# A change to a kernel

A Trainium2 kernel in raw Bass. Each change is traced through the code before it is run; then its result is given, and at the end why.

## The inputs

From the reference program:

~~~python
kernel_name = 'mk_lm_tower_d2_tok_ids768_r4_8aaa90'
~~~

The reference program's inputs, by name, type and shape:

~~~text
x: int32 [8, 512]
L0_tok_wte: float32 [50257, 192]
L0_tok_W_proj: float32 [512, 192]
L0_tok_ln_w: float32 [192]
L0_tok_ln_b: float32 [192]
L0_tok_W_val: float32 [512, 192]
L0_tok_W_out: float32 [192, 512]
L0_tok_trace0: float32 [8, 64, 64]
L0_attn_W_qkv: float32 [192, 576]
L0_attn_W_proj: float32 [192, 192]
L0_attn_b_proj: float32 [192]
L0_attn_proj_mat: float32 [44, 16]
L0_ffn_phi: float32 [192, 64, 1]
L0_ffn_scale: float32 [1]
L0_ffn_w1: float32 [64, 192, 768]
L0_ffn_b1: float32 [64, 768]
L0_ffn_w2: float32 [64, 768, 192]
L0_ffn_b2: float32 [64, 192]
L1_attn_w_qkv: float32 [192, 576]
L1_attn_b_qkv: float32 [576]
L1_attn_w_proj: float32 [192, 192]
L1_attn_b_proj: float32 [192]
L1_ffn_ln1_g: float32 [192]
L1_ffn_ln1_b: float32 [192]
L1_ffn_qkv_w: float32 [192, 576]
L1_ffn_qkv_b: float32 [576]
L1_ffn_proj_w: float32 [192, 192]
L1_ffn_proj_b: float32 [192]
L1_ffn_ln2_g: float32 [192]
L1_ffn_ln2_b: float32 [192]
L1_ffn_gate_w: float32 [192, 8]
L1_ffn_w1: float32 [8, 192, 768]
L1_ffn_b1: float32 [8, 768]
L1_ffn_w2: float32 [8, 768, 192]
L1_ffn_b2: float32 [8, 192]
~~~

## The kernel

This version passes the check below. Parts that the changes do not touch are left out, as marked.

~~~python
import concourse.bass as bass
from concourse import mybir
F32 = mybir.dt.float32
BF16 = mybir.dt.bfloat16
I32 = mybir.dt.int32
U32 = mybir.dt.uint32
ALU = mybir.AluOpType
ACT = mybir.ActivationFunctionType
AX = mybir.AxisListType
RED = bass.bass_isa.ReduceOp
P = 128
B, S, D = 8, 512, 192
# ... lines 13 to 18 left out
NG, HG = 3, 4
# ... lines 20 to 102 left out
    def wait(self, eng, b, k):
        eng.wait_ge(self.sem, b * self.per + (k + self.credit))
# ... lines 105 to 117 left out
    m.ps = nc.alloc_psum_tensor("ps", [P, 8, 512], F32).ap()
# ... lines 119 to 151 left out
    ps = m.ps
# ... lines 153 to 368 left out
def linear_attention(nc, m, io):
# ... lines 370 to 386 left out
    ps, xts = m.ps, io.la_xt
# ... lines 388 to 445 left out
    def products(pe, b, j, t, kind, free, done):
        free.wait(pe, b, t - 1)
        for at, w, bank, to in ((0, D + FH, 0, 0), (D + FH, FH, 1, D)):
            for c in range(NC):
                ins = pe.matmul(ps[:, 2 * (t % 2) + bank, to:to + w], XTs[j][:, c, t * P:(t + 1) * P],
# ... lines 451 to 550 left out
    with nc.Block(no_gpsimd_drain=True) as block:
# ... lines 552 to 578 left out
        def _(v):
# ... lines 580 to 597 left out
            def batch(b, j, behind, ahead=True):
# ... lines 599 to 604 left out
                if behind:
# ... lines 606 to 614 left out
        def _(pe):
# ... lines 616 to 625 left out
            def batch(b, i, j, behind):
# ... lines 627 to 633 left out
                if behind:
# ... lines 635 to 660 left out
    with nc.Block(no_gpsimd_drain=True) as block:
# ... lines 662 to 672 left out
        def _(v):
# ... lines 674 to 704 left out
            def batch(b, behind):
# ... lines 706 to 708 left out
                if behind:
                    normalise(b - 1, 0)
                chain(b, link, 2)
                if behind:
                    normalise(b - 1, 1)
                chain(b, link, 3)
                if behind:
# ... lines 716 to 740 left out
        def _(pe):
# ... lines 742 to 763 left out
            def project(b):
                ot.wait(pe, b, 2)
                for t in range(T):
                    to = ps[:, 6 + t // 2, t % 2 * D:(t % 2 + 1) * D]
                    pe.matmul(to, OT[:, 0, t * P:(t + 1) * P], Wp[:, 0, :], start=True, stop=False)
                    ins = pe.matmul(to, OT[0:D - P + 1, 1, t * P:(t + 1) * P], Wp[0:D - P + 1, 1, :],
                                    start=False, stop=True)
                ins.then_inc(pr.sem, 1)
            def batch(b, i, j, behind):
# ... lines 773 to 775 left out
                if behind:
# ... lines 777 to 779 left out
                if behind:
# ... lines 781 to 784 left out
                if behind:
                    project(b - 1)
# ... lines 787 to 794 left out
            project(B - 1)
# ... lines 796 to 803 left out
def soft_moe(nc, m, io):
# ... lines 805 to 825 left out
    ps = m.ps
# ... lines 827 to 871 left out
    xb, xt, xc, lg, lc, ln, dt, dn, dnc, cx, cc, ct, ctc, xs, xsc = (S1(n) for n in (
        "rows_normed", "rows_turned", "rows_turned_copied", "logits_turned", "logits_copied", "logits",
# ... lines 874 to 884 left out
    with nc.Block(no_gpsimd_drain=True) as block:
# ... lines 886 to 927 left out
        def _(act):
# ... lines 929 to 933 left out
            def logits(b, j):
                mx.wait(act, b, 1)
                ln.wait(act, b, -1)
                act.activation(LT[j], ps[0:NE, 4 * j + 2, :], ACT.Copy).then_inc(lc.sem, 1)
                dn.wait(act, b, -1)
                act.activation(DT[j], ps[0:NE, 4 * j + 2, :], ACT.Exp, bias=mt[j], accum_out=rt[j]).then_inc(ex.sem, 1)
# ... lines 940 to 945 left out
            side_by_side(act, (turned, logits, combine, store))
        @block.tensor
        def _(pe):
# ... lines 949 to 959 left out
            def logits(b, j):
                xc.wait(pe, b, 1)
                xsc.wait(pe, b, -1)
                for c in range(NC):
                    ins = pe.matmul(ps[0:NE, 4 * j + 2, :], phi[:, c, :], XT[j][:, c, :],
                                    start=(c == 0), stop=(c == NC - 1))
                ins.then_inc(lg.sem, 1)
# ... lines 967 to 995 left out
            side_by_side(pe, (turn, logits, turn_logits, turn_dispatch, slots, turn_combine))
# ... lines 997 to 1134 left out
def quantised_attention(nc, m, io):
# ... lines 1136 to 1138 left out
    half = lambda a: a.rearrange("p b g s -> p b (g s)").bitcast(BF16)[:, :, NG * S:2 * NG * S].rearrange(
        "p b (g s) -> p b g s", g=NG)
# ... lines 1141 to 1145 left out
    after = g2.at
# ... lines 1147 to 1155 left out
    ps = m.ps
# ... lines 1157 to 1398 left out
    with nc.Block(no_gpsimd_drain=True) as block:
# ... lines 1400 to 1443 left out
        def _(act):
# ... lines 1445 to 1447 left out
            for b in range(B):
                for n in range(N1):
                    h, u = n // 2, n % 2
                    nbs.wait(act, b, n + 1)
                    for t in (2 * u, 2 * u + 1):
                        bank = ps[:, 2 * (n % 4) + t % 2, :]
                        ins = act.activation(bank, bank, ACT.Exp, bias=nb[n % 4][:, t % 2:t % 2 + 1],
# ... lines 1455 to 1679 left out
def routed_attention(nc, m, io):
# ... lines 1681 to 1687 left out
    MB, before, allb = gx(P, [T + 1, NX], BF16), gx(P, [P], BF16), gx(P, [P], BF16)
# ... lines 1689 to 1706 left out
    ps, ra = m.ps, m.wk[1]
# ... lines 1708 to 1772 left out
    with nc.Block(no_gpsimd_drain=True) as block:
# ... lines 1774 to 1798 left out
        def _(act):
# ... lines 1800 to 1803 left out
            with act.Fori(0, B) as b:
# ... lines 1805 to 1811 left out
                for s in range(2 * NC):
# ... lines 1813 to 1816 left out
                    bank = ps[0:DC, (6, 7, 4, 5)[s], :]
                    act.activation(QK[k][:, c, :], bank, ACT.Copy)
                    act.activation(PT[k][0][:, c, :], bank, ACT.Copy).then_inc(qc.sem, 1)
# ... lines 1820 to 1929 left out
    os_, sh, ot, pr, xx = S1("out_copied", NG), S1("sums_placed", NG), S1("out_normalised"), \
# ... lines 1931 to 1934 left out
    gv, gr, xa, gt, gc, lp, lc, mk, rk, po = SG("var"), SG("rstd"), SG("rows_normed"), SG("rows_turned", 2), \
        SG("rows_turned_copied", 2), SG("logits"), SG("logits_copied"), SG("masks"), SG("ranks"), SG("places")
# ... lines 1937 to 1944 left out
    with nc.Block(no_gpsimd_drain=True) as block:
# ... lines 1946 to 1965 left out
                sp.dma_start(xd[bass.ds(at, TR)], xd[NX * PART * TR:(NX * PART + 1) * TR]).then_inc(m.padded, 16)
                if n % 2 == 0:
                    load_weights(sp, io, m, n // 2)
        @block.tensor
        def _(pe):
            for s in (st, av, pr):
                s.start(pe)
            pe.wait_ge(s_c, 5)
            turned = ps[0:3 * NH, 0:4, :].bitcast(BF16)
            for b in range(B):
                for t in range(T):
                    at = b % 2 * S + t * P
                    ins = pe.transpose(turned[:, b // 2, at:at + P],
                                       BP[:, b * T + t, :, :].rearrange("p k h -> p (k h)"), m.identb)
                if b in (1, 3, B - 1):
                    ins.then_inc(s_bt, 1)
            pe.wait_ge(s_b0, 1)
            pe.wait_ge(s_bc, 2)
            def scores(b, j, e):
                g, c = e // 2 // T, e // 2 % T
                ex.wait(pe, b, e - 2)
                for q in range(2):
                    h = HG * g + 2 * (e % 2) + q
                    ins = pe.matmul(ps[:, 2 * (e % 3) + q, :], ST_[j][1][0:KR + 3, h, c * P:(c + 1) * P],
                                    ST_[j][0][0:KR + 3, h, :], start=True, stop=True)
                ins.then_inc(st.sem, 1)
            def project(b, j, half):
                if half == 0:
                    ot.wait(pe, b, 1)
                else:
                    xx.wait(pe, b, 1)
                for t in range(2):
                    for g in range(NG):
                        q = (2 * half + t) * P
                        ins = pe.matmul(ps[:, 6 + j, t * D:(t + 1) * D], OT[:, g, q:q + P], Wp[:, g, :],
                                        start=(g == 0), stop=(g == NG - 1))
                ins.then_inc(pr.sem, 1)
            def turn_rows(p, c, bank):
                for t in range(T):
                    ins = pe.transpose(ps[0:DC, bank, t * P:(t + 1) * P],
                                       XA[p % 2][:, t, HEAD + c * DC:HEAD + (c + 1) * DC], m.ident)
                ins.then_inc(gt.sem, 1)
            def logits(p, bank):
                gc.wait(pe, p, 2)
                for t in range(T):
                    for c in range(NC):
                        ins = pe.matmul(ps[:, bank, t * NX:(t + 1) * NX], XT2[:, c, t * P:(t + 1) * P], gw[:, c, :],
                                        start=(c == 0), stop=(c == NC - 1))
                ins.then_inc(lp.sem, 1)
            def ranks(p, bank):
                mk.wait(pe, p, 1)
                masks = MB.rearrange("p t x -> p (t x)")
                pe.matmul(ps[:, bank, RANK:RANK + (T + 1) * NX], before, masks, start=True, stop=False)
                for u in range(T):
                    ins = pe.matmul(ps[:, bank, RANK + (u + 1) * NX:RANK + (T + 1) * NX], allb, masks[:, 0:(T - u) * NX],
                                    start=False, stop=(u == T - 1))
                ins.then_inc(rk.sem, 1)
            def batch(b, j, behind, ahead=True):
                for n in range(NS):
                    g, c = n // T, n % T
                    if n + 1 < NS:
                        scores(b, j, 2 * n + 2)
                        scores(b, j, 2 * n + 3)
                    elif ahead:
                        pe.wait_ge(sl[1 - j], 16 * NL2 * ((b + 1) // 2 + 1))
                        scores(b + 1, 1 - j, 0)
                        scores(b + 1, 1 - j, 1)
                    ex.wait(pe, b, 2 * n + 2)
                    if c == 0:
                        if g == 2:
                            os_.wait(pe, b, 1)
                        elif g == 0:
                            os_.wait(pe, b, -1)
                            if b > 1:
                                lc.wait(pe, b - 2, 1)
                        else:
                            xx.wait(pe, b, 0)
                    for c_, q in [(c, q) for q in range(HG)]:
                        h = HG * g + q
                        ins = pe.matmul(ps[32 * q:32 * q + 32, 6 + (j + g) % 2, :],
# ... lines 2046 to 2055 stand in the diff
                        turn_rows(b - 1, 0, 7 - j)
                    if behind and n == 9:
                        gc.wait(pe, b - 1, 1)
                        turn_rows(b - 1, 1, 7 - j)
                    if behind and n == 11:
                        logits(b - 1, 7 - j)
            pe.wait_ge(sl[0], 16 * NL2)
            scores(0, 0, 0)
# ... lines 2064 to 2071 stand in the diff
            turn_rows(B - 1, 0, 0)
            turn_rows(B - 1, 1, 2)
            logits(B - 1, 4)
            ranks(B - 1, 5)
        @block.scalar
        def _(act):
            ex.start(act)
            act.wait_ge(s_bt, 3)
            act.activation(BT[:, B // 2:B, :].rearrange("p (u b) s -> p u (b s)", u=2),
                           ps[0:3 * NH, 2:4, :].bitcast(BF16), ACT.Copy).then_inc(s_bc, 1)
            def turned_copy(p, c, bank):
                gt.wait(act, p, c + 1)
                lp.wait(act, p, 0)
                act.activation(XT2[:, c, :], ps[0:DC, bank, :], ACT.Identity, bias=gb2[:, 1, c:c + 1],
                               scale=gb2[:, 0, c:c + 1]).then_inc(gc.sem, 1)
            for b in range(B):
                for e in range(2 * NS):
                    st.wait(act, b, e + 1)
                    av.wait(act, b, e // 2 - 1)
                    act.activation(PF[e // 2 % 2][:, 2 * (e % 2):2 * (e % 2) + 2, :],
                                   ps[:, 2 * (e % 3):2 * (e % 3) + 2, :], ACT.Exp, scale=HD ** -0.5
                                   ).then_inc(ex.sem, 1)
                    if b and e in (19, 21):
                        turned_copy(b - 1, e // 2 - 9, 7 - b % 2)
            turned_copy(B - 1, 0, 0)
            turned_copy(B - 1, 1, 2)
            act.wait_ge(s_d, 1)
            act.activation(d, d, ACT.Exp).then_inc(s_e, 1)
        @block.vector
        def _(v):
            for s in (os_, ot, xx):
                s.start(v)
            shift = Link(v, s_c)
            for k in range(3):
                shift(v.tensor_copy(BP[:, :, k, :], M))
                if k < 2:
                    shift(v.tensor_tensor(M, M, BP[:, :, k, :], ALU.subtract))
            for u, done in enumerate((s_b0, s_bc)):
                v.wait_ge(s_bt, u + 1)
                v.tensor_copy(BT[:, 2 * u:2 * u + 2, :].rearrange("p b s -> p (b s)"),
                              ps[0:3 * NH, u, :].bitcast(BF16)).then_inc(done, 1)
            chain, gate = Link(v, s_l3), Link(v, s_gl)
# ... lines 2114 to 2125 stand in the diff
                gate(ins)
            def constants(p):
                ln_constants(v, gate, m.ST[:, p, :, :], wk2[0], wk2[1], mean2, var2)
                v.tensor_scalar(var2, var2, 1.0 / D, EPS, ALU.mult, ALU.add).then_inc(gv.sem, 1)
            def norm(p):
                gr.wait(v, p, 1)
                if p > 1:
                    v.wait_ge(s_sc[1], 16 * T * (p - 1))
                for t in range(T):
# ... lines 2135 to 2142 stand in the diff
            def best_two(p):
                lc.wait(v, p, 1)
                for t in range(T):
                    ins = v.max(VM[:, p * T + t, :], LG[:, t, :])
                gate(ins)
                for t in range(T):
                    ins = v.max_index(IX[:, t, :], VM[:, p * T + t, :], LG[:, t, :])
                gate(ins)
                gate(v.tensor_copy(IF, IX[:, :, 0:2].rearrange("p t k -> p k t")))
# ... lines 2152 to 2162 stand in the diff
                gate(v.tensor_reduce(IF, OH, AX.X, ALU.add))
                if p > 1:
                    v.wait_ge(s_sc[1], 16 * T * (p - 1))
                v.tensor_copy(POS[p % 2], IF).then_inc(po.sem, 1)
            for b in range(B):
                j, rows = b % 2, X[b % 2]
                for t in range(T):
                    chain(v.tensor_scalar(rows[:, t, :], m.H[:, b, t, :], m.mean[:, b, t:t + 1], m.rstd[:, b, t:t + 1],
                                          ALU.subtract, ALU.mult))
                chain(v.tensor_tensor(rows, rows, bp[:, None, :].to_broadcast([P, T, D]), ALU.add))
                if b:
                    add_projection(b - 1)
                    constants(b - 1)
                for g in range(NG):
                    if b and g == 1:
                        norm(b - 1)
                    if b and g == 2:
                        logits(b - 1, 7 - j)
                    av.wait(v, b, T * (g + 1))
                    v.tensor_copy(OS[:, g, :], ps[:, 6 + (j + g) % 2, :]).then_inc(os_.sem, 1)
                    os_.wait(v, b, g + 1)
                    v.tensor_scalar(spare, OS[:, g, 0:1], 1.0, None, ALU.mult)
                    chain(v.stream_shuffle(OT[:, g, :], OS[:, g, :], mask=[HD + n % HD for n in range(32)]))
                    chain(v.reciprocal(OT[:, g, :], OT[:, g, :]))
                    ins = v.tensor_tensor(OT[:, g, :], OT[:, g, :], OS[:, g, :], ALU.mult)
                ins.then_inc(ot.sem, 1)
                if b:
                    best_two(b - 1)
            add_projection(B - 1)
            constants(B - 1)
# ... lines 2193 to 2199 stand in the diff
            gate(v.tensor_scalar(CI, CI, 8, None, ALU.logical_shift_right))
            gate(v.tensor_copy(NTE, CI))
            x, y, step = NTE, EA, 1
            while step < NX:
                v.tensor_copy(y[:, 0:step], x[:, 0:step])
                gate(v.tensor_tensor(y[:, step:NX], x[:, step:NX], x[:, 0:NX - step], ALU.add))
                x, y, step = y, (EB if y is EA else EA), 2 * step
            passed = CMP2
            gate(v.tensor_tensor(passed, ioT[:, :, None].to_broadcast([P, NTILE, NX]),
                                 x[:, None, :].to_broadcast([P, NTILE, NX]), ALU.is_ge))
            gate(v.tensor_reduce(TF, passed, AX.X, ALU.add))
            v.tensor_scalar(m.TE, TF, NX - 1.0, None, ALU.min)
            gate(v.tensor_tensor(passed, passed, NTE[:, None, :].to_broadcast([P, NTILE, NX]), ALU.mult))
            gate(v.tensor_reduce(TG, passed, AX.X, ALU.add))
            gate(v.tensor_tensor(TG, ioT, TG, ALU.subtract))
            gate(v.scalar_tensor_tensor(out=TG, in0=TF, scalar=float(PART), in1=TG, op0=ALU.mult, op1=ALU.add))
            v.tensor_scalar(m.TID, TG, float(NX * PART), None, ALU.min).then_inc(s_te, 1)
            v.tensor_tensor(d, VM[:, :, 1], VM[:, :, 0], ALU.subtract).then_inc(s_d, 1)
            v.wait_ge(s_e, 1)
            gate(v.tensor_scalar(m.GT[:, :, 1], d, 1.0, None, ALU.add))
            gate(v.reciprocal(m.GT[:, :, 0], m.GT[:, :, 1]))
            gate(v.tensor_tensor(m.GT[:, :, 1], m.GT[:, :, 0], d, ALU.mult))
        @block.gpsimd
        def _(pool):
            def rstd(p):
                gv.wait(pool, p, 1)
                pool.tensor_tensor(rstd2, var2, half2, ALU.pow).then_inc(gr.sem, 1)
            def scale(p):
                gt.wait(pool, p, 2)
                pool.tensor_tensor(XA[p % 2][:, :, HEAD:RW], XA[p % 2][:, :, HEAD:RW],
                                   lg_[:, None, :].to_broadcast([P, T, D]), ALU.mult).then_inc(s_gb, 1)
                pool.wait_ge(s_gb, 2 * p + 1)
                pool.tensor_tensor(XA[p % 2][:, :, HEAD:RW], XA[p % 2][:, :, HEAD:RW],
                                   lb_[:, None, :].to_broadcast([P, T, D]), ALU.add).then_inc(s_gb, 1)
            def send(p, k):
                pool.iota(to_row[p % 2], [[1, T]], base=k * NT * P + p * S, channel_multiplier=T).then_inc(s_ir, 1)
                pool.wait_ge(s_ir, 2 * p + k + 1)
                pool.wait_ge(s_gb, 2 * p + 2)
                po.wait(pool, p, 1)
                for t in range(T):
                    pool.indirect_dma_start(xd, bass.IndirectOffsetOnAxis(ap=POS[p % 2][:, k, t:t + 1], axis=0),
                                            XA[p % 2][:, t, :], None).then_inc(s_sc[k], 16)
            rstd(0)
            scale(0)
            for p in range(B):
                send(p, 0)
                if p + 1 < B:
                    rstd(p + 1)
                pool.wait_ge(s_sc[0], 16 * T * (p + 1))
                send(p, 1)
                if p + 1 < B:
                    scale(p + 1)
            pool.wait_ge(s_sc[1], 16 * T * B)
def load_weights(sp, io, m, n):
    x = sp.value_load(m.TE[0:1, n:n + 1], min_val=0, max_val=NX - 1)
    sp.dma_start(m.WR[n % NW], io.re_w[bass.ds(x, 1)].rearrange("o p w -> (o p) w")).then_inc(m.wl[n % NW], 16)
def routed_experts(nc, m, io):
    ps, GT, WR, wl = m.ps, m.GT, m.WR, m.wl
    xd, yd = io.routed_in, io.routed_out
    sem = lambda name: SEMS.new(nc, name)
    w = Cut(m.arena, E_AT, END)
    two = lambda shape: [w(P, shape) for _ in range(2)]
    XM, XT, HT, YM = two([2, HEAD + 2 * P]), two([2, TR]), two([KH, TR]), two([2, D])
    back = [w(P, [2], I32) for _ in range(4)]
    xm = [sem(f"re_rows_loaded{j}") for j in range(2)]
    m.ym = [nc.alloc_semaphore(f"re_rows_stored{j}") for j in range(2)]
    S2 = lambda n, per=1: Signal(nc, f"re_t_{n}", per, 2 * per)
    xt, xc, hp, gl, yp, yc, yf = S2("rows_turned"), S2("rows_turned_copied"), S2("hidden", 3), S2("gelu", 3), \
        S2("out"), S2("out_copied"), S2("out_buffer_free")
    xd_t = xd.rearrange("(n p h) d -> n p h d", p=P, h=2)
    unit = lambda k: ps[:, 1 + k, 0:TR]
    with nc.Block(no_gpsimd_drain=True) as block:
        @block.sync
        def _(sp):
            def load_rows(n):
                at = sp.value_load(m.TID[0:1, n:n + 1], min_val=0, max_val=NX * PART)
                rows = xd_t[bass.ds(at, 1)].rearrange("o p h d -> (o p) h d")
                xc.wait(sp, n, -1)
                sp.dma_start(XM[n % 2][:, :, 0:RW], rows).then_inc(xm[n % 2], 16)
                sp.dma_start(XM[n % 2][:, :, RW:HEAD + 2 * P], rows[:, :, HEAD + P:RW]).then_inc(xm[n % 2], 16)
# ... lines 2280 to 2467 left out
~~~

## The check

Each version is built for the chip and then run in the instruction-level simulator with its race detector on. The run must end, and the outputs must be finite and agree with the reference within bounds. A version can fail by a data race, a semaphore race, a deadlock, NaN or inf, wrong values, a read of memory that it has not written, or a refusal by the build. The simulator fills memory that was never written with NaN and refuses most reads of bytes that still belong to an earlier tile. The race detector takes semaphore waits and drains, with what follows from them, as order. Queue order serves between TensorE's matmuls and transposes, except in the row-tile case below; on another engine it does not order a compute instruction's write after an earlier compute instruction's read, whatever the distance. It also counts as data races, when nothing orders them, two engines on one PSUM bank and 32-partition quadrant, reads included; two matmuls from different row tiles of one tiling mode into one bank and quadrant; and two Pool instructions in which different Q7 cores both read or both write the same 16 partitions, the cores being counted from each operand's start partition. A wait on an engine's compute instruction covers its earlier compute instructions. Most reads of SBUF or PSUM bytes last written under another tensor's name are refused, padding included.

## Change 1, to the kernel above

~~~diff
--- before.py
+++ after.py
@@ -2046,10 +2046,10 @@
                                         VT[:, b, c_, h, :], PF[n % 2][:, q, :],
                                         start=(c == 0), stop=(c == T - 1))
                     ins.then_inc(av.sem, 1)
-                    if b > 1 and n == 1:
+                    if b > 1 and n == 3:
                         ranks(b - 2, 7 - j)
-                    if behind and n in (1, 3):
-                        project(b - 1, 1 - j, n // 2)
+                    if behind and n in (2, 3):
+                        project(b - 1, 1 - j, n - 2)
                     if behind and n == 8:
                         xa.wait(pe, b - 1, 1)
                         os_.wait(pe, b, 2)
@@ -2064,8 +2064,8 @@
             scores(0, 0, 1)
             for b in range(B):
                 batch(b, b % 2, b > 0, b + 1 < B)
+            project(B - 1, 1, 0)
             ranks(B - 2, 7)
-            project(B - 1, 1, 0)
             project(B - 1, 1, 1)
             ex.wait(pe, B - 1, 2 * NS)
             xa.wait(pe, B - 1, 1)
@@ -2114,12 +2114,14 @@
             def add_projection(b):
                 rows = X[b % 2]
                 for half in range(2):
+                    if half and b:
+                        read_ranks(b - 1, 6 + b % 2)
                     pr.wait(v, b, half + 1)
-                    if half == 0 and b:
-                        places(b - 1, 6 + b % 2)
                     v.tensor_tensor(rows[:, 2 * half:2 * half + 2, :],
                                     ps[:, 6 + b % 2, 0:2 * D].rearrange("p (t d) -> p t d", t=2),
                                     rows[:, 2 * half:2 * half + 2, :], ALU.add).then_inc(xx.sem, 1)
+                if b:
+                    places(b - 1)
                 xx.wait(v, b, 2)
                 for t in range(T):
                     ins = v.bn_stats(m.ST[:, b, t, :], rows[:, t, :])
@@ -2135,8 +2137,8 @@
                     ins = v.tensor_scalar(XA[p % 2][:, t, HEAD:RW], X[p % 2][:, t, :], mean2[:, t:t + 1],
                                           rstd2[:, t:t + 1], ALU.subtract, ALU.mult)
                 ins.then_inc(xa.sem, 1)
+            def logits(p, bank):
                 v.tensor_tensor(m.H[:, p, :, :], m.H[:, p, :, :], X[p % 2], ALU.add)
-            def logits(p, bank):
                 lp.wait(v, p, 1)
                 v.tensor_scalar(LG, ps[:, bank, 0:T * NX].rearrange("p (t n) -> p t n", t=T), 1.0, None, ALU.mult
                                 ).then_inc(lc.sem, 1)
@@ -2152,11 +2154,12 @@
                 gate(v.tensor_tensor(OH, io8[:, None, None, :].to_broadcast([P, 2, T, NX]),
                                      IF[:, :, :, None].to_broadcast([P, 2, T, NX]), ALU.is_equal))
                 v.tensor_tensor(MB[:, 0:T, :], OH[:, 0, :, :], OH[:, 1, :, :], ALU.add).then_inc(mk.sem, 1)
-            def places(p, bank):
+            def read_ranks(p, bank):
                 rk.wait(v, p, 1)
                 ranks = ps[:, bank, RANK:RANK + (T + 1) * NX].rearrange("p (t x) -> p t x", x=NX)
                 gate(v.tensor_tensor(RK, ranks[:, 0:T, :], row0[:, None, :].to_broadcast([P, T, NX]), ALU.add))
                 gate(v.tensor_tensor(row0, ranks[:, T, :], row0, ALU.add))
+            def places(p):
                 for k in range(2):
                     ins = v.tensor_tensor(OH[:, k, :, :], OH[:, k, :, :], RK, ALU.mult)
                 gate(ins)
@@ -2193,7 +2196,8 @@
             norm(B - 1)
             logits(B - 1, 4)
             best_two(B - 1)
-            places(B - 1, 5)
+            read_ranks(B - 1, 5)
+            places(B - 1)
             v.tensor_copy(m.PADS, row0)
             gate(v.tensor_tensor(row0, row0, part0, ALU.subtract))
             gate(v.tensor_scalar(CI, row0, TR - 1.0, None, ALU.add))
~~~

### Trace

1. Hunks in order.
- PE batch: `ranks(b - 2, 7 - j)` moves from n == 1 to n == 3. `project(b - 1, 1 - j, …)` moves from n in (1, 3) to n in (2, 3), with halves n - 2 = 0, 1. This touches bank 7 - j and semaphores mk, rk, ot, xx, pr.
- PE tail: `project(B - 1, 1, 0)` now stands before `ranks(B - 2, 7)`. Both use bank 7.
- `add_projection`: the rank read moves from between `pr.wait(v, b, 1)` and the first add to just before `pr.wait(v, b, 2)`. The remainder of `places` follows both adds.
- `norm`/`logits`: the m.H add moves from `norm` into `logits`, ahead of `lp.wait`.
- `places` is split into `read_ranks(p, bank)` and `places(p)`.
- Vector tail: `read_ranks(B - 1, 5)` then `places(B - 1)`.

2. Banks. Scores use `2 * (e % 3) + q`, which is banks 0 to 5. Attention output uses `6 + (j + g) % 2`: for j = 0 that is 6, 7, 6. `project(b - 1, 1 - j, …)` writes `ps[:, 6 + j, …]` with its own j equal to 1 - j, so bank 7 - j, columns 0 to 383. Ranks write columns from RANK in the same bank 7 - j. The value of RANK is not printed, but the bank is the same. All of these outputs cover 128 partitions, so all four quadrants are shared.

3. First trips. At b = 0 nothing is behind. At b = 1, j = 1: project(0, 0, 0) at n = 2 into bank 6, and project(0, 0, 1) at n = 3 after `xx.wait(pe, b, 1)`, that is, after the first add of batch 0. `b > 1` is false, so there are no ranks, and on the Vector side `if half and b` is false. The two matmul groups and the adds alternate through pr and xx. At g == 1 (n = 4) attention output enters bank 6 after `xx.wait(pe, b, 0)`, which asks for both adds of batch 0. This trip is ordered.

4. Trip b = 2, j = 0, bank 7. PE order is:
- n = 2: scores 6 and 7, AV into bank 6, then project(1, 1, 0) into bank 7, pr first increment.
- n = 3: scores 8 and 9, `ex.wait(pe, b, 8)`, AV into bank 6, then `ranks(0, 7)` into bank 7 after `mk.wait(pe, 0, 1)`.
- then project(1, 1, 1) after `xx.wait(pe, 1, 1)`.
Vector order in add_projection(1): `pr.wait(v, 1, 1)`, add half 0 reading `ps[:, 7, 0:2 * D]` with an xx increment, then `read_ranks(0, 7)` after rk, then `pr.wait(v, 1, 2)`, and add half 1.

5. Question: is the half-0 add's read of bank 7 ordered against `ranks(0, 7)` writing bank 7? The add needs only pr's first increment, which comes before ranks on PE. For the other direction PE needs a wait that implies the add has finished. The mk increment comes from `best_two(0)`, which Vector runs at the end of trip 1, before add_projection(1). The ex waits come from ScalarE, whose loop waits on st and av only (turned copies come at e 19 and 21). The os_ wait of this batch comes at g == 2, and `xx.wait(pe, 1, 1)` is issued after ranks. Nothing closes it: TensorE writes and VectorE reads one bank × quadrant unordered. As the Trainium skill's PSUM page says, disjoint columns do not help, since collisions go by bank and quadrant.

6. Second question: is read_ranks ordered against project half 1? Vector runs `rk.wait(v, 0, 1)` and then reads bank 7 in two tensor_tensor instructions. PE after ranks waits only for `xx.wait(pe, 1, 1)`, which the half-0 add, already before read_ranks, satisfies. PE then writes bank 7 columns 0 to 383. The guard `pr.wait(v, b, half + 1)` comes after the rank read. This pair is also unordered. In the old code ranks preceded project half 0, and the read came after pr's first increment and before the first xx, so it was closed on both sides.

7. Middle trip b = 5, j = 1: ranks(3, 6) against the half-0 add of batch 4 in bank 6, with the same waits and the same gap. Tail: project(7, 1, 0), ranks(6, 7), project(7, 1, 1). The add of half 0 of batch 7 reads bank 7 while ranks(6, 7) waits only for mk of batch 6. It has both gaps as well.

8. Could it hang first? PE ranks needs mk from the earlier trip. PE half 1 needs the half-0 add, which needs pr 1 only. Vector read_ranks needs rk, issued before PE's xx wait. Vector half 1 needs pr 2. There is no cycle.

9. Are accumulation bits harmed? Ranks start with `start=True` and clear bank 7's bits on these quadrants. Project half 0 has already completed its groups, and half 1 starts its own, so data in the other columns stays. Values would be right apart from collisions.

10. Moved reads. At g == 1, `xx.wait(pe, b, 0)` asks for both adds of b - 1. read_ranks stands before the second add on Vector, so the wait covers it. RK is gated before `places` multiplies it. OH is rewritten only by best_two at the end of the trip. POS still waits on s_sc[1].

11. The m.H add in `logits` reads X[p % 2], which is rewritten for batch p + 2, a full trip later, while H[:, p] has its other reader earlier. The logits call for B - 1 exists in the tail, so every batch still gets the add. All new operands are those of before, and no H or X access gains a new engine.

12. The forecast is a data race on PSUM bank 7, first possible at b = 2: the half-0 projection add against ranks, and then read_ranks against projection half 1. Both lack ordering by any printed semaphore, and they recur on every later trip. No build refusal or deadlock comes ahead of them.

Verdict before the run: it fails with a data race (chance of passing: 3 in 100).

### Result

The version failed with a data race.

~~~text
PsumBankConflict: PSUM bank conflict (core 0): DVE READ(ps) and the earlier PE WRITE(ps) both use PSUM bank 7, partitions 0-31, and nothing orders them: the earlier instruction is PE instruction #4557 and engine DVE is only synchronized with PE instructions through #4544.
Prior Instruction I-12896 :  PE Matmult out=[dt.float32@ps_set+4000:[[4096, 128], [1, 8]]] in=[dt.bfloat16@arena_set+22208:[[103936, 128], [1, 8]], dt.bfloat16@arena_set+22384:[[103936, 128], [1, 128]]] start_tensor_calc=False stop_tensor_calc=True tile_size=(128, 128) tile_position=(0, 0)  update:S[ra_gate_ranks]++1
Current Instruction I-14720 : DVE TensorTensor wait:S[ra_projected]>=4 out=[dt.float32@arena_set+6912:[[51968, 128], [1, 384]]] in=[dt.float32@ps_set+3584:[[4096, 128], [1, 384]], dt.float32@arena_set+6912:[[51968, 128], [1, 384]]] op=AluOpType.add  update:S[ra_x_stored]++1
~~~

## Trying a fix

Step 5: #4557, updating `ra_gate_ranks`, is the last `ranks(0, 7)` matmul, 13 after #4544, the end of `project(1, 1, 0)`; I-14720 is the half-0 add. Step 6's pair and the tail need closing too. Waiting for xx before ranks, and reading ranks after pr 2, orders both.

~~~diff
--- before.py
+++ after.py
@@ -2048,4 +2048,5 @@
                     ins.then_inc(av.sem, 1)
                     if b > 1 and n == 3:
+                        xx.wait(pe, b - 1, 1)
                         ranks(b - 2, 7 - j)
                     if behind and n in (2, 3):
@@ -2066,4 +2067,5 @@
                 batch(b, b % 2, b > 0, b + 1 < B)
             project(B - 1, 1, 0)
+            xx.wait(pe, B - 1, 1)
             ranks(B - 2, 7)
             project(B - 1, 1, 1)
@@ -2115,7 +2117,7 @@
                 rows = X[b % 2]
                 for half in range(2):
+                    pr.wait(v, b, half + 1)
                     if half and b:
                         read_ranks(b - 1, 6 + b % 2)
-                    pr.wait(v, b, half + 1)
                     v.tensor_tensor(rows[:, 2 * half:2 * half + 2, :],
                                     ps[:, 6 + b % 2, 0:2 * D].rearrange("p (t d) -> p t d", t=2),
~~~

The half-0 add now precedes ranks, and both ranks and projection half 1 precede the rank read. The second xx increment follows that read and guards the bank's next use. Half 1 writes columns 0 to 383, so the rank columns keep their data. The half-0 add needs only the first pr increment, so no cycle appears. The repeated xx wait asks for one count, and the next increment follows it. Left-out signal code or a hidden fault in the moved H add remains the risk. Chance of passing: 90 in 100.

The patched version passed the check.

The run confirms that the three hunks together pass; none was tested alone, and the patched version was not run on a chip. The patch cures the fault and keeps the move of `ranks` between the projection halves. It gives up the overlap of `ranks` with the half-0 add, and `read_ranks` now waits for projection half 1. The later xx wait inside `project` for half 1 asks for the same count.

## Why change 1 failed

The PSUM skill page gives the rule: two engines on one bank and quadrant need an order, even with disjoint columns. Before the change, `ranks` stood ahead of project half 0, so the first pr increment covered it before the half-0 add.

On a chip, overlap of the two would raise `PSUM_COLLISION` and spoil data, by the skill page. Whether they overlap depends on timing, and that is not run.

The trace in hindsight. The forecast was right. Step 5 decided it.

Step 10 is false in one place: "OH is rewritten only by best_two". `places` also writes it with `v.tensor_tensor(OH[:, k, :, :], OH[:, k, :, :], RK, ALU.mult)`. That stays on VectorE and changes nothing here.

Step 2 left RANK open. The output of the last `ranks` matmul starts 416 columns into its bank, which gives 416 - 4 × 8 = 384. The columns are disjoint from 0 to 383, and only the bank rule bites.

Step 11 puts the rewrite of `X[p % 2]` "a full trip later". It is nearer: the moved add runs at `g == 2` of trip p + 1, and the rewrite opens trip p + 2. `lc.wait(v, p, 1)` in `best_two(p)` stands between them and covers the add, so nothing changes here.

Step 6's second race also follows from the code, but no run showed it. The patched version lacks it because `pr.wait` for half 1 now precedes the rank read.

To carry over. When a matmul group is moved past another group in the same PSUM bank, check every pair of a PE write and another engine's access to that bank and a shared 32-partition quadrant. Waits must order each pair one way or the other, even where the columns are disjoint.
